# A change to a kernel

A Trainium2 kernel in raw Bass. Each change is traced through the code before it is run; then its result is given, and at the end why.

## The inputs

From the reference program:

~~~python
kernel_name = 'mk_seq_preln_d1_jaxref_r4_f49497'
_drawn_inputs = setup_inputs
def setup_inputs(seed: int=0):
    np.random.seed(seed)
    _w = jnp.asarray
    def _L0_attn_setup():
        import jax, jax.numpy as jnp
        import numpy as np
        D_MODEL = 512
        GN_EPS = 1e-05
        key = jax.random.key(seed)
        ks = jax.random.split(key, 6)
        B, T, D = (4, 512, D_MODEL)
        s = 1.0 / np.sqrt(D)
        return {'x': jax.random.normal(ks[0], (B, T, D), dtype=jnp.float32), 'Wr': jax.random.normal(ks[1], (D, D), dtype=jnp.float32) * s, 'Wk': jax.random.normal(ks[2], (D, D), dtype=jnp.float32) * s, 'Wv': jax.random.normal(ks[3], (D, D), dtype=jnp.float32) * s, 'Wo': jax.random.normal(ks[4], (D, D), dtype=jnp.float32) * s, 'decay': jnp.ones((D,), dtype=jnp.float32) * 0.99, 'gn_weight': jnp.ones((D,), dtype=jnp.float32), 'gn_bias': jnp.zeros((D,), dtype=jnp.float32)}
    _L0_attn_in = _L0_attn_setup()
    def _L0_ffn_setup():
        import jax, jax.numpy as jnp
        import numpy as np
        E = 64
        K = 4
        H = 512
        I = 384
        C = 64
        B, S = (1, 512)
        key = jax.random.key(seed)
        ks = jax.random.split(key, 8)
        sh = 1.0 / np.sqrt(H).astype(np.float32)
        si = 1.0 / np.sqrt(I).astype(np.float32)
        return {'x': jax.random.normal(ks[0], (B, S, H), jnp.float32), 'w_router': jax.random.normal(ks[1], (E, H), jnp.float32) * sh, 'w_gate': jax.random.normal(ks[2], (E, H, I), jnp.float32) * sh, 'w_up': jax.random.normal(ks[3], (E, H, I), jnp.float32) * sh, 'w_down': jax.random.normal(ks[4], (E, I, H), jnp.float32) * si, 'w_sh_gate': jax.random.normal(ks[5], (H, I), jnp.float32) * sh, 'w_sh_up': jax.random.normal(ks[6], (H, I), jnp.float32) * sh, 'w_sh_down': jax.random.normal(ks[7], (I, H), jnp.float32) * si}
    _L0_ffn_in = _L0_ffn_setup()
    _d = {'L0_attn_x': _L0_attn_in['x'], 'L0_attn_Wr': _L0_attn_in['Wr'], 'L0_attn_Wk': _L0_attn_in['Wk'], 'L0_attn_Wv': _L0_attn_in['Wv'], 'L0_attn_Wo': _L0_attn_in['Wo'], 'L0_attn_decay': _L0_attn_in['decay'], 'L0_attn_gn_weight': _L0_attn_in['gn_weight'], 'L0_attn_gn_bias': _L0_attn_in['gn_bias'], 'L0_ffn_w_router': _L0_ffn_in['w_router'], 'L0_ffn_w_gate': _L0_ffn_in['w_gate'], 'L0_ffn_w_up': _L0_ffn_in['w_up'], 'L0_ffn_w_down': _L0_ffn_in['w_down'], 'L0_ffn_w_sh_gate': _L0_ffn_in['w_sh_gate'], 'L0_ffn_w_sh_up': _L0_ffn_in['w_sh_up'], 'L0_ffn_w_sh_down': _L0_ffn_in['w_sh_down']}
    _x0 = _d['L0_attn_x']
    _d['L0_attn_x'] = jax.random.normal(jax.random.fold_in(jax.random.key(seed), 1), (2, 1024, 512), dtype=_x0.dtype)
    del _x0
    return _d
def setup_inputs(seed=0):
    import zlib
    import numpy as np
    out = dict(_drawn_inputs(seed))
    spreads = {'L0_attn_decay': (0.9900000095367432, 0.2),
     'L0_attn_gn_weight': (1.0, 0.2),
     'L0_attn_gn_bias': (0.0, 0.1)}
    factors = {}
    for name, (base, spread) in spreads.items():
        noise = np.random.default_rng([zlib.crc32(name.encode()), seed]).standard_normal(out[name].shape)
        drawn = base * np.exp(spread * noise) if base else spread * noise
        out[name] = jnp.asarray(drawn.astype(out[name].dtype))
    for name, factor in factors.items():
        out[name] = (out[name] * factor).astype(out[name].dtype)
    return out
~~~

## The kernel

This version passes the check below. Parts that the changes do not touch are left out, as marked.

~~~python
from contextlib import ExitStack
import concourse.bass as bass
from concourse import mybir
F32 = mybir.dt.float32
F32R = mybir.dt.float32r
U32 = mybir.dt.uint32
I32 = mybir.dt.int32
BF16 = mybir.dt.bfloat16
ALU = mybir.AluOpType
ACT = mybir.ActivationFunctionType
AX = mybir.AxisListType
P = 128
SEQS, T, D = 2, 1024, 512
TOKENS = SEQS * T
KC = D // P
TILES = T // P
HALF = 512
STEPS = KC * T // HALF
E, TOPK, I, C = 64, 4, 384, 64
IC = I // P
ROW = D + E
# ... lines 22 to 26 left out
W = KC * I
SLOTS = 3
PIECES = 2
FILL = 2 * PIECES * 16
# ... lines 31 to 36 stand in the diff
    xt_dram = nc.dram_tensor("xt_dram", [TOKENS // P, P, D], F32, kind="Internal").ap()
    with ExitStack() as ctx:
        def sem(name):
            return ctx.enter_context(nc.semaphore(name))
        def sem2(name):
            return [sem(f"{name}{u}") for u in range(2)]
        bank = [ctx.enter_context(nc.psum_tensor(f"bank{i}", [P, 512], F32)) for i in range(8)]
        ps_r, ps_k, ps_v, ps_t = bank[0:2], bank[2:4], bank[4:6], bank[6:8]
        ps_y, ps_l, ps_mean = [ps_r[0], ps_v[0], ps_r[1], ps_v[1]], ps_k, ps_k[1]
        ps_g, ps_u, ps_xt, ps_ht, ps_d = bank[0:2], bank[2:4], bank[4], bank[5], bank[6:8]
        ps_tok = ps_ht[:, I:I + P]
        start = (nc.sbuf_base + 63) // 64 * 64
        top = [start]
        def room(size):
            at = top[0]
            top[0] += size
            return at
        def tile(name, shape, dt=F32, at=None):
            size = 4
            for n in shape[1:]:
                size *= n
            return nc.alloc_sbuf_tensor_at(name, shape, dt, offset=room((size + 31) // 32 * 32) if at is None else at)
# ... lines 59 to 68 left out
        wo_at = room(2 * KC * D * 4)
# ... lines 70 to 76 left out
        RING = 4
        ring = [tile(f"ring{i}", [P, D], at=ring_at + i * 2048) for i in range(RING)]
        assert ring_at + RING * 2048 <= top[0]
        xhi_at = room(4 * K4)
        x_hi = tile("x_hi", [P, KC, T], F32R, at=xhi_at)
        scale_at, inv_at, out_at = room(4 * K4), room(4 * K4), room(8 * K4)
        scale, inv = tile("scale", [P, KC, T], at=scale_at), tile("inv", [P, KC, T], at=inv_at)
        out_hi, out_lo = (tile(f"out_{n}", [P, KC, T], F32R, at=out_at + i * 4 * K4) for i, n in enumerate(("hi", "lo")))
        raw = [tile(f"{n}_raw", [P, KC, D], at=out_at + i * 2 * K4) for i, n in enumerate(("wr", "wv", "wk", "wo"))]
        rx_at, vx_at, st_at = room(K4), room(K4), room(K4)
        r_sb = [tile(f"r_sb{u}", [P, HALF], at=rx_at + u * 2048) for u in range(2)]
        v_sb = [tile(f"v_sb{u}", [P, HALF], at=vx_at + u * 2048) for u in range(2)]
        state = [tile(f"state{u}", [P, HALF], at=st_at + u * 2048) for u in range(2)]
        carry = tile("carry", [P, KC])
        row = tile("row", [P, D], at=st_at)
        pos_i = tile("pos_i", [P, T], I32, at=st_at)
        xin_at, xn_at, xw_at = room(K4), room(K4), room(K4)
        xin = [tile(f"xin{u}", [P, D], at=xin_at + u * 2048) for u in range(2)]
        xn = [tile(f"xn{u}", [P, D], at=xn_at + u * 2048) for u in range(2)]
        kv = tile("kv", [P, HALF], at=xw_at)
        x2_second = tile("x2_second", [P, TILES, D], at=inv_at)
        x2 = [ring[n % RING] for n in range(TILES)] + [x2_second[:, n, :] for n in range(TILES)]
        xw_spots = [xw_at, xw_at + 2048, vx_at, vx_at + 2048]
# ... lines 100 to 106 stand in the diff
        rstd = [tile(f"rstd{u}", [P, 1]) for u in range(4)]
        neg_mean = [tile(f"neg_mean{u}", [P, 1]) for u in range(4)]
        shift = [tile(f"shift{u}", [P, 1]) for u in range(4)]
# ... lines 110 to 116 left out
        mask = tile("mask", [P, TILES, E], BF16, at=xn_at)
        wgt = tile("wgt", [P, TILES, E], at=xn_at + 2048)
# ... lines 119 to 121 left out
        cand = tile("cand", [E, 2 * C], at=xin_at + 1024)
        slots = tile("slots", [E, C], at=xin_at + 512)
        bump = tile("bump", [E, C], at=xin_at + 768)
        tok2 = tile("tok2", [E, 2, C], at=xin_at)
# ... lines 126 to 132 left out
        arena_end = top[0]
        top[0] = xhi_at
        sh_sb = tile("sh_sb", [P, 3, W])
# ... lines 136 to 151 stand in the diff
        xg = [[tile(f"xg{r}{u}", [P, ROW], at=wo_at + (2 * r + u) * ROW * 4) for u in range(2)] for r in range(3)]
        assert 6 * ROW * 4 <= 2 * KC * D * 4
        ctx.enter_context(nc.sbuf_tensor("arena", [P, (arena_end - nc.sbuf_base + 3) // 4], F32))
# ... lines 155 to 158 left out
        def down(r, u, e):
            return slot(r, u)[:, e, 2, :].rearrange("p (c n) -> p c n", c=IC)
        sh_gu = [sh_sb[:, w, :].rearrange("p (c n) -> p c n", c=KC) for w in range(2)]
        sh_dn = sh_sb[:, 2, :].rearrange("p (c n) -> p c n", c=IC)
        def fill_matrix(eng, j, r, u, k):
            for e in range(2):
                src = (w_gate, w_up, w_down)[k][bass.ds(j * 4 + (u * 2 + e), 1)].rearrange("a (p c) n -> (a p) (c n)", p=P)
                for h in range(PIECES):
                    cols = slice(h * W // PIECES, (h + 1) * W // PIECES)
                    eng.dma_start(slot(r, u)[:, e, k, cols], src[:, cols]).then_inc(w_full[(2 * r + u) % SLOTS][k], 16)
# ... lines 169 to 177 stand in the diff
        dec_in, vectors_in = sem("dec_in"), sem("vectors_in")
        raw_in = [sem(f"raw_in{i}") for i in range(4)]
        router_in = sem("router_in")
# ... lines 181 to 200 left out
        dve_seq = sem("dve_seq")
# ... lines 202 to 208 left out
        y_ready = sem("y_ready")
        x2_done, xw_ready = sem("x2_done"), sem("xw_ready")
        xw_turned, xwT_ready = sem("xw_turned"), sem("xwT_ready")
        logit_ready, logit_copied = sem("logit_ready"), sem("logit_copied")
        x2_stored, xw_stored, xwT_stored = ([sem(f"{n}{i}") for i in range(4)] for n in ("x2_stored", "xw_stored", "xwT_stored"))
# ... lines 214 to 219 stand in the diff
        tok_ready, tok_turned, idx_ready = sem("tok_ready"), sem("tok_turned"), sem("idx_ready")
        w_full = [[sem(f"w_full{s}_{k}") for k in range(3)] for s in range(SLOTS)]
# ... lines 222 to 224 left out
        g_ready, u_ready, sg_ready, gu_ready, gu_turned, guT_ready, d_ready = (
            [sem(f"{n}{u}") for u in range(3)]
            for n in ("g_ready", "u_ready", "sg_ready", "gu_ready", "gu_turned", "guT_ready", "d_ready"))
        y_out, ym_ready, yS_ready = sem2("y_out"), sem2("ym_ready"), sem("yS_ready")
# ... lines 229 to 231 left out
        added = sem("added")
# ... lines 233 to 243 left out
        class Steps:
            def __init__(self, eng, s):
                self.eng, self.s, self.base, self.n = eng, s, 0, 0
            def then(self, ins, apart=False):
                self.n += 1
                ins.then_inc(self.s, 1)
# ... lines 250 to 256 left out
        def _(sp):
            def load_x(n, place):
                dst, full, _ = place(n)
                sp.dma_start(dst[:, :], x[n * P:(n + 1) * P, :]).then_inc(full, 16)
            def wait(s, v):
                need(sp, s, v)
                if not isinstance(v, int):
                    sp.nop(nofuse=True)
            def load_matrix(j, r, u, k):
# ... lines 266 to 272 stand in the diff
                load_x(n, xin_place)
            sp.dma_start(dec[:, 0, :], decay.rearrange("(p c) -> p c", c=KC)).then_inc(dec_in, 16)
            for n in range(2, 4):
                load_x(n, xin_place)
            for i, w in enumerate((wr, wv, wk)):
                sp.dma_start(raw[i][:, :, :], w.rearrange("(p c) n -> p c n", c=KC)).then_inc(raw_in[i], 16)
            sp.dma_start(gnw_sb[:, :], gn_w.rearrange("(p c) -> p c", c=KC)).then_inc(vectors_in, 16)
            sp.dma_start(gnb_sb[:, :], gn_b.rearrange("(p c) -> p c", c=KC)).then_inc(vectors_in, 16)
            sp.dma_start(raw[3][:, :, :], wo.rearrange("(p c) n -> p c n", c=KC)).then_inc(raw_in[3], 16)
            for n in range(4, 6):
                load_x(n, xin_place)
            sp.dma_start(router_sb[:, :, :], w_router.rearrange("(p c) n -> p c n", c=KC)).then_inc(router_in, 16)
            for n in range(6, TILES + 2):
                sp.wait_ge(xn_ready, n - 6 + 1 if n < TILES else n - TILES + 5)
                load_x(n, xin_place)
            sp.wait_ge(xn_ready, TILES)
            for n in range(RING):
                load_x(n, xc_place)
            for n in range(RING, TILES):
                sp.wait_ge(xn_ready, TILES + n - RING + 1)
                load_x(TILES + n - 2, xin_place)
                sp.wait_ge(x2_stored[n % RING], 16)
                sp.wait_ge(xw_ready, n - RING + 1)
                load_x(n, xc_place)
            for n in range(2 * TILES - 2, 2 * TILES):
                sp.wait_ge(xn_ready, n - 1)
                load_x(n, xin_place)
            sp.wait_ge(vscaled, 2 * STEPS)
            for n in range(TILES, 2 * TILES, 2):
                sp.dma_start(x2_second[:, n - TILES:n - TILES + 2, :],
                             x[n * P:(n + 2) * P, :].rearrange("(a p) m -> p a m", p=P)).then_inc(xc_place(n)[1], 16)
            sp.wait_ge(k_ready, 2 * STEPS)
            sp.wait_ge(out_done, 2 * STEPS)
            for k in range(3):
                load_matrix(0, 0, 0, k)
            for k, w in enumerate((sh_gate, sh_up, sh_down)):
                sp.dma_start(sh_sb[:, k, :], w.rearrange("(p c) n -> p (c n)", p=P)).then_inc(sh_full, 16)
# ... lines 310 to 337 stand in the diff
            for j in range(SHARED - 1, GROUPS):
                group(j, j % 3, last=j == GROUPS - 1, shared=j + 1 < SHARED)
        @block.gpsimd
        def _(pool):
# ... lines 342 to 360 left out
            for i in (0, 2):
                for c in range(KC):
                    if c == 0:
                        pool.wait_ge(hi_ready, i + 1)
                    ins = pool.tensor_tensor(w_lo[i][:, c, :], raw[i][:, c, :], w_hi[i][:, c, :].bitcast(F32), ALU.subtract)
                ins.then_inc(lo_ready, 1)
# ... lines 367 to 383 left out
            def add_row(n):
# ... lines 385 to 388 left out
                pool.tensor_tensor(x2[n][:, :], x2[n][:, :], row[:, :], ALU.add).then_inc(xrow_done, 1)
# ... lines 390 to 449 left out
            def gather(j, r, u):
                need(pool, xg_turned[u], j - 2)
                need(pool, wcol_ready[u], j - 2)
                seq.then(pool.tensor_copy(gidx[r][u][:, :], pair_idx[:, bass.ds(j * 2 + u, 1)]), apart=True)
                pool.indirect_dma_start(out=xg[r][u][:, :], out_offset=None, in_=xw_dram[:, :],
                                        in_offset=bass.IndirectOffsetOnAxis(ap=gidx[r][u][:, :], axis=0),
                                        ).then_inc(xg_full[r][u], 16)
            def add_group(j, thirds, r):
# ... lines 458 to 490 stand in the diff
            add_group(1, 0, 1)
            before = seq.n
            with pool.Fori(0, (GROUPS - 4) // 3) as i:
                seq.loop(i, 6, before)
                for n in range(3):
                    for u in range(2):
                        gather(i * 3 + (n + 4), (n + 4) % 3, u)
# ... lines 498 to 501 left out
            pool.wait_ge(added, landed(GROUPS - 1, (GROUPS - 1) // 3, (GROUPS - 1) % 3, 1))
        @block.scalar
        def _(act):
# ... lines 505 to 512 left out
            def step(s):
# ... lines 514 to 517 left out
                if s == STEPS:
                    act.wait_ge(logit_ready, TILES)
                    for i in range(4):
                        act.wait_ge(xwT_stored[i], 16 * TILES // 4)
# ... lines 522 to 524 left out
                if s == STEPS:
                    act.wait_ge(xw_turned, TILES)
                    for i in range(4):
                        act.wait_ge(xw_stored[i], 16 * TILES // 4)
                act.activation(v_sb[u][:, :], ps_v[u][:, :], ACT.Copy).then_inc(vcopy_done, 1)
            def out_high(s):
# ... lines 531 to 535 left out
                if s == STEPS:
                    act.wait_ge(y_ready, TILES)
# ... lines 538 to 543 left out
                               bias=shift[u][:, :]).then_inc(xn_ready, 1)
            def turned_xw(n):
                b = n // TILES
# ... lines 547 to 564 stand in the diff
            def exponentials(b):
                act.wait_ge(diff_ready, 2 * (b + 1))
                act.activation(wgt[:, :, :], wgt[:, :, :], ACT.Exp).then_inc(exp_done, 1)
# ... lines 568 to 603 left out
                for n in turned_after(s):
                    turned_x(n)
            out_high(STEPS - 1)
# ... lines 607 to 613 stand in the diff
                    turned_x(TILES + 1 + i)
                if i + 2 < TILES:
                    norm_x(TILES + 2 + i, 3 + 2 * i)
            for s in range(STEPS, 2 * STEPS):
                step(s)
                if s > STEPS:
                    out_high(s - 1)
# ... lines 621 to 636 stand in the diff
                act.activation(xT[u][:, :, :], ps_xt[:, :].rearrange("p (c t) -> p c t", c=KC),
                               ACT.Copy).then_inc(xT_ready[u], 1)
            def silu(j, n, u):
                act.wait_ge(g_ready[n], j + 1)
                need(act, gu_ready[n], j)
                act.activation(sg[n][:, :], ps_g[u][:, 0:I], ACT.Silu).then_inc(sg_ready[n], 1)
            def shared_out(t, place):
                act.wait_ge(d_ready[2], t + 1)
                act.activation(yS[:, place, :], ps_d[1][:, :], ACT.Copy).then_inc(yS_ready, 1)
            def group(j, thirds, r, left=LEAD):
                last, shared = left == 0, left >= LEAD
                def pair_out(u):
                    act.wait_ge(d_ready[u], j + 1)
                    need(act, m_ready[u], j)
                    act.activation(y[u][:, :], ps_d[0][:, :], ACT.Copy).then_inc(y_out[u], 1)
                    if left > u:
                        fill_matrix(act, j + 1 + u, (r + 1 + u) % 3, 1 - u, 2)
                if shared:
# ... lines 655 to 662 stand in the diff
                    turned_tokens(j + 1, 0)
                silu(j, 1, 0)
# ... lines 665 to 673 stand in the diff
                act.activation(guT[2][:, :, :], ps_xt[:, 0:I].rearrange("p (c t) -> p c t", c=IC),
                               ACT.Copy).then_inc(guT_ready[2], 1)
# ... lines 676 to 687 stand in the diff
                group(j, 0, j)
            with act.Fori(0, (SHARED - 4) // 3) as i:
                for n in range(3):
                    group(i * 3 + (n + 3), i + 1, n)
            for j in range(SHARED - 1, GROUPS):
                group(j, j // 3, j % 3, left=GROUPS - 1 - j)
        @block.vector
        def _(dve):
            seq = Steps(dve, dve_seq)
            norms = [0, 0]
            def give_variance(var):
                dve.tensor_scalar(var_eps[norms[0] % 4][:, :], var, LN_EPS, None, ALU.add).then_inc(var_ready, 1)
# ... lines 700 to 722 left out
            def x_low(n):
# ... lines 724 to 728 left out
                for k in range(KC):
                    t = slice(i * P, (i + 1) * P)
                    ins = dve.tensor_tensor(x_lo[k][:, t], ps_t[bank_n][:, k * P:(k + 1) * P],
                                            x_hi[:, k, t].bitcast(F32), ALU.subtract)
                ins.then_inc(xlo_ready, 1)
# ... lines 734 to 755 left out
            def partition_variance(b):
# ... lines 757 to 760 left out
                dve.scalar_tensor_tensor(out=gtmp[:, 2:3], in0=gtmp[:, 1:2], scalar=gtmp[:, 1:2], in1=gmv[:, 1:2],
                                         op0=ALU.mult, op1=ALU.add).then_inc(gpart_ready, 1)
# ... lines 763 to 772 left out
            def residual(n):
                dve.wait_ge(y_ready, n + 1)
                dve.wait_ge(xrow_done, n + 1)
                dve.scalar_tensor_tensor(out=x2[n][:, :], in0=ps_y[n % 4][:, :], scalar=grstd[:, :], in1=x2[n][:, :],
                                         op0=ALU.mult, op1=ALU.add).then_inc(x2_done, 1)
                dve.wait_ge(x2_done, n + 1)
                row_stats(x2[n])
            def second_norm(n):
                if 4 <= n < TILES:
                    dve.wait_ge(xw_turned, n - 3)
                    dve.wait_ge(xw_stored[n % 4], 16)
                normalise(x2[n], xw[n]).then_inc(xw_ready, 1)
# ... lines 785 to 787 left out
            def pick(b, h):
                tiles = slice(h * TILES // 2, (h + 1) * TILES // 2)
                dve.wait_ge(logit_copied, b * TILES + tiles.stop)
# ... lines 791 to 797 left out
                dve.tensor_tensor(wgt[:, tiles, :], logits[:, tiles, 0:E],
                                  top8[:, tiles, 0:1].to_broadcast([P, TILES // 2, E]), ALU.subtract).then_inc(diff_ready, 1)
# ... lines 800 to 804 left out
                dve.tensor_scalar(mask[:, tiles, :], logits[:, tiles, 0:E], TAKEN, None, ALU.is_equal).then_inc(mask_ready, 1)
                seq.then(dve.memset(logits[:, tiles, E:], SENTINEL))
            def make_keys(b):
                dve.wait_ge(mask_turned, 2 * (b + 1))
                dve.scalar_tensor_tensor(out=key[:, 0:HALF], in0=ps_t[0][:, :], scalar=MEMBER, in1=ramp[:, :],
                                         op0=ALU.mult, op1=ALU.add).then_inc(keys_made, 1)
                dve.wait_ge(keys_made, b + 1)
            def best_rounds(b, rounds):
                keys = key[:, 0:HALF + b * C]
                for k in rounds:
                    found = best[:, 8 * k:8 * k + 8]
                    if k < C // 8 - 1:
                        seq.then(dve.max(found, keys))
                        seq.then(dve.match_replace(keys, found, keys, -1.0))
                    else:
                        dve.max(found, keys).then_inc(best_ready, 1)
                        dve.wait_ge(best_ready, b + 1)
# ... lines 822 to 849 left out
            for c in range(KC):
                ins = dve.tensor_tensor(w_lo[1][:, c, :], raw[1][:, c, :], w_hi[1][:, c, :].bitcast(F32), ALU.subtract)
            ins.then_inc(v_lo_ready, 1)
# ... lines 853 to 925 left out
            def gated(j, n, u):
                dve.wait_ge(sg_ready[n], j + 1)
                dve.wait_ge(u_ready[n], j + 1)
                need(dve, gu_turned[n], j)
                dve.tensor_tensor(gu[n][:, :], sg[n][:, :], ps_u[u][:, 0:I], ALU.mult).then_inc(gu_ready[n], 1)
            def turn_copy(j, n, src):
                dve.wait_ge(gu_turned[n], j + 1)
                need(dve, d_ready[n], j)
                dve.tensor_copy(guT[n][:, :, :], src[:, 0:I].rearrange("p (c t) -> p c t", c=IC)).then_inc(guT_ready[n], 1)
# ... lines 935 to 944 left out
            pick(1, 1)
            make_keys(1)
# ... lines 947 to 955 stand in the diff
            seq.then(dve.tensor_tensor(slots[:, :], slots[:, :], bump[:, :], ALU.subtract))
            for h in range(2):
                dve.tensor_scalar(tok2[:, h, :], slots[:, :], -1.0, float(TOKENS), ALU.mult, ALU.add).then_inc(tok_ready, 1)
            dve.wait_ge(tok_turned, 1)
            dve.tensor_copy(pair_idx[0:C, :], chunk(ps_g[0][0:C, 0:E], 0, 2)).then_inc(idx_ready, 1)
            dve.tensor_copy(pair_idx[C:P, :], chunk(ps_g[0][C:P, 0:E], 1, 2)).then_inc(idx_ready, 1)
            dve.tensor_copy(pair_tok[0:C, :], chunk(ps_g[0][0:C, 0:E], 0, 2)).then_inc(pair_tok_ready, 1)
# ... lines 963 to 969 stand in the diff
                    dve.wait_ge(added, landed_before(j, thirds, r, u))
                dve.tensor_copy(ym[u][:, :], ps_d[0][:, :]).then_inc(ym_ready[u], 1)
            def same_tokens(j, r, u):
# ... lines 973 to 975 left out
                dve.scalar_tensor_tensor(out=midx[r][u][:, :], in0=twice[:, :], scalar=float(TOKENS), in1=tok_col[u][:, :],
                                         op0=ALU.mult, op1=ALU.add).then_inc(midx_ready[u], 1)
# ... lines 978 to 980 left out
            def group(j, thirds, r, shared=True, first=False):
                for u in range(2):
                    dve.tensor_copy(tok_col[u][:, :], pair_tok[:, bass.ds(j * 2 + u, 1)]).then_inc(tok_col_ready[u], 1)
                    dve.wait_ge(xg_full[r][u], thirds * 16 + 16)
                    dve.tensor_copy(wcol[r][u][0:C, :], xg[r][u][0:C, bass.ds(j * 4 + (D + 2 * u), 1)])
                    dve.tensor_copy(wcol[r][u][C:P, :], xg[r][u][C:P, bass.ds(j * 4 + (D + 2 * u + 1), 1)]).then_inc(wcol_ready[u], 1)
                dve.wait_ge(tok_col_ready[0], j + 1)
                same_tokens(j, r, 0)
                if shared:
                    gated(j + LEAD, 2, 1)
                if not first:
                    merged_out(j - 1, thirds - (r == 0), (r + 2) % 3, 1)
                gated(j, 0, 0)
                if shared:
                    turn_copy(j + LEAD, 2, ps_xt)
                turn_copy(j, 0, ps_ht)
                dve.wait_ge(tok_col_ready[1], j + 1)
                same_tokens(j, r, 1)
                merged_out(j, thirds, r, 0)
                gated(j, 1, 0)
                turn_copy(j, 1, ps_ht)
# ... lines 1002 to 1015 left out
        def _(pe):
            def turn_x(n):
# ... lines 1018 to 1020 left out
                for c in range(KC):
                    ins = pe.transpose(ps_t[bank_n][:, c * P:(c + 1) * P], chunk(xn[n % 2][:, :], c), ident[:, :])
                ins.then_inc(xn_turned, 1)
            def output_rows():
                pe.wait_ge(vectors_in, 16 * 2)
                pe.wait_ge(raw_in[3], 16)
                for ps, vector in ((ps_v[1], gnw_sb), (ps_k[1], gnb_sb)):
                    for c in range(KC):
                        ins = pe.matmul(ps[:, :], vector[:, c:c + 1].to_broadcast([P, P]), raw[3][:, c, :],
                                        start=(c == 0), stop=(c == KC - 1))
                    ins.then_inc(rows_ready, 1)
            def step(s):
# ... lines 1033 to 1039 left out
                for i, (ps, free, ready) in enumerate(((ps_r, sig_done, r_ready), (ps_v, vcopy_done, v_ready),
# ... lines 1041 to 1050 left out
                    for n, (w, xp) in enumerate(parts):
                        ins = pe.matmul(ps[u][:, :], w, xp, start=(n == 0), stop=(n == len(parts) - 1))
                    ins.then_inc(ready, 1)
# ... lines 1054 to 1057 left out
            def project(n):
# ... lines 1059 to 1069 left out
                for m, (o, w) in enumerate(parts):
                    ins = pe.matmul(ps_y[n % 4][:, :], o, w, start=(m == 0), stop=(m == len(parts) - 1))
                ins.then_inc(y_ready, 1)
            def turn_xw(n):
# ... lines 1074 to 1082 left out
                for c in range(KC):
                    ins = pe.transpose(ps_t[bank_n][:, c * P:(c + 1) * P], chunk(xw[n][:, :], c), ident[:, :])
                ins.then_inc(xw_turned, 1)
            def router(n):
# ... lines 1087 to 1091 left out
                for c in range(KC):
                    ins = pe.matmul(ps_l[n % 2][:, 0:E], xwT[n][:, c, :], router_sb[:, c, :],
                                    start=(c == 0), stop=(c == KC - 1))
                ins.then_inc(logit_ready, 1)
            def turn_masks(b, h):
# ... lines 1097 to 1100 left out
                for i in range(TILES // 2):
                    ins = pe.matmul(ps_t[0][h * E:(h + 1) * E, i * P:(i + 1) * P], mask[:, h * (TILES // 2) + i, :],
                                    ident_half[:, :], start=True, stop=True)
                ins.then_inc(mask_turned, 1)
            def move_best(b):
                pe.wait_ge(best_ready, b + 1)
                pe.matmul((ps_t[1], ps_u[0])[b][0:E, 0:C], ident[:, E:P], best[:, :], start=True, stop=True).then_inc(best_moved, 1)
# ... lines 1108 to 1138 left out
            for s in range(STEPS, 2 * STEPS):
# ... lines 1140 to 1143 left out
                if s == STEPS + 4:
                    move_best(0)
            first_projections(1)
            for i in range(TILES, 2 * TILES):
                if i + 4 < 2 * TILES:
                    project(i + 4)
                turn_xw(i)
# ... lines 1151 to 1160 stand in the diff
                ins.then_inc(ready, 1)
            def turn_shared(t):
                pe.wait_ge(gu_ready[2], t + 1)
                if isinstance(t, int) and t < LEAD:
                    need(pe, guT_ready[2], t)
                for c in range(IC):
                    ins = pe.transpose(ps_xt[:, c * P:(c + 1) * P], chunk(gu[2][:, :], c, IC), ident[:, :])
                ins.then_inc(gu_turned[2], 1)
            def down_shared(t):
                pe.wait_ge(guT_ready[2], t + 1)
                need(pe, yS_ready, t)
                for c in range(IC):
                    ins = pe.matmul(ps_d[1][:, :], guT[2][:, c, :], sh_dn[:, c, :],
                                    start=(c == 0), stop=(c == IC - 1))
                ins.then_inc(d_ready[2], 1)
            def turn_tokens(j, thirds, r, u, shared_done):
                pe.wait_ge(xg_full[r][u], thirds * 16 + 16)
                if u == 0:
                    pe.wait_ge(guT_ready[2], shared_done)
                    need(pe, xT_ready[1], j)
                else:
                    pe.wait_ge(xT_ready[0], j + 1)
                for c in range(KC):
                    ins = pe.transpose(ps_xt[:, c * P:(c + 1) * P], chunk(xg[r][u][:, 0:D], c), ident[:, :])
# ... lines 1185 to 1203 stand in the diff
            pe.wait_ge(idx_ready, 2)
            pe.wait_ge(pair_tok_ready, 3)
            def turn_tokens_of_pair(j, u):
                pe.wait_ge(tok_col_ready[u], j + 1)
                need(pe, same_ready[1 - u], j + u)
                pe.matmul(ps_tok[:, :], tok_col[u][:, :].to_broadcast([P, P]), ident[:, :],
                          start=True, stop=True).then_inc(tok_row_ready[u], 1)
            def merge_pair(j, u):
                pe.wait_ge(same_ready[u], j + 1)
                pe.wait_ge(y_out[u], j + 1)
                pe.matmul(ps_d[0][:, :], same[u][:, :], y[u][:, :], start=True, stop=True).then_inc(m_ready[u], 1)
            def group(j, thirds, r, last=False, shared=True, first=False):
                shared_done = j + (LEAD + 1) if shared else SHARED + LEAD
                def weights_in(u, k):
                    pe.wait_ge(w_full[(2 * r + u) % SLOTS][k], thirds * (2 * FILL) + FILL * ((2 * r + u) // SLOTS + 1))
                def gate_and_up(u):
                    pe.wait_ge(xT_ready[u], j + 1)
                    for w, (ps, ready) in enumerate(((ps_g[0], g_ready[u]), (ps_u[0], u_ready[u]))):
                        weights_in(u, w)
                        need(pe, (sg_ready, gu_ready)[w][1 - u], j + u)
                        for c in range(KC):
                            for e in range(2):
                                ins = pe.matmul(ps[e * C:(e + 1) * C, 0:I], xT[u][:, c, e * C:(e + 1) * C],
                                                gate_up(r, u, e, w)[:, c, :], start=(c == 0), stop=(c == KC - 1))
                        ins.then_inc(ready, 1)
                def turn_gated(n):
                    pe.wait_ge(gu_ready[n], j + 1)
                    if n == 0:
                        need(pe, guT_ready[1], j)
                    else:
                        pe.wait_ge(guT_ready[0], j + 1)
                    for c in range(IC):
                        ins = pe.transpose(ps_ht[:, c * P:(c + 1) * P], chunk(gu[n][:, :], c, IC), ident[:, :])
                    ins.then_inc(gu_turned[n], 1)
                def down_pair(u):
                    pe.wait_ge(guT_ready[u], j + 1)
                    weights_in(u, 2)
                    need(pe, ym_ready[1 - u], j + u)
                    for c in range(IC):
                        for e in range(2):
                            ins = pe.matmul(ps_d[0][e * C:(e + 1) * C, :], guT[u][:, c, e * C:(e + 1) * C],
                                            down(r, u, e)[:, c, :], start=(c == 0), stop=(c == IC - 1))
                    ins.then_inc(d_ready[u], 1)
# ... lines 1247 to 1253 stand in the diff
                if not shared:
                    merge_pair(j - 1, 1)
                if shared:
                    pe.wait_ge(xT_ready[1], j + 1)
                    turn_shared(j + LEAD)
                turn_gated(0)
                if shared:
                    down_shared(j + LEAD)
                down_pair(0)
                turn_tokens_of_pair(j, 1)
                if not last:
                    turn_tokens(j + 1, thirds + (r + 1) // 3, (r + 1) % 3, 0, shared_done)
                merge_pair(j, 0)
                gate_and_up(1)
                if not last:
                    turn_tokens(j + 1, thirds + (r + 1) // 3, (r + 1) % 3, 1, shared_done)
                turn_gated(1)
                down_pair(1)
            for u in range(2):
                turn_tokens(0, 0, 0, u, LEAD)
# ... lines 1274 to 1306 left out
~~~

## The check

Each version is built for the chip and then run in the instruction-level simulator with its race detector on. The run must end, and the outputs must be finite and agree with the reference within bounds. A version can fail by a data race, a semaphore race, a deadlock, NaN or inf, wrong values, a read of memory that it has not written, or a refusal by the build. The simulator fills memory that was never written with NaN and refuses most reads of bytes that still belong to an earlier tile.

## Change 1, to the kernel above

~~~diff
--- before.py
+++ after.py
@@ -31,6 +31,7 @@
 ADD = 16
 LEAD = 3
 SHARED = TOKENS // P - LEAD
+LATE = TOKENS // P - LEAD
 def moe_block(nc, x, wr, wk, wv, wo, decay, gn_w, gn_b, w_router, w_gate, w_up, w_down,
               sh_gate, sh_up, sh_down, out):
     xw_dram = nc.dram_tensor("xw_dram", [TOKENS, ROW], F32, kind="Internal").ap()
@@ -100,7 +101,8 @@
         xw_ring = [tile(f"xw_ring{i}", [P, D], at=a) for i, a in enumerate(xw_spots)]
         xw = [xw_ring[n % 4] for n in range(TILES)] + [tile(f"xw{n}", [P, D], at=(xin_at if n < 2 else scale_at) + n * 2048) for n in range(TILES)]
         xwT_ring = [tile(f"xwT{i}", [P, KC, P], at=a) for i, a in enumerate((rx_at, rx_at + 2048, vx_at, vx_at + 2048))]
-        xwT = [xwT_ring[n % 2] for n in range(TILES)] + [xwT_ring[n % 4] for n in range(TILES)]
+        xwT_late = [tile(f"xwT_late{i}", [P, KC, P], at=wo_at + (2 + i) * ROW * 4) for i in range(4)]
+        xwT = [xwT_ring[n % 2] for n in range(TILES)] + xwT_ring + xwT_late
         stats = tile("stats", [P, 6])
         mv = [tile(f"mv{u}", [P, 2]) for u in range(4)]
         var_eps = [tile(f"var_eps{u}", [P, 1]) for u in range(4)]
@@ -136,16 +138,16 @@
         xT = [tile(f"xT{u}", [P, KC, P]) for u in range(2)]
         xS = [tile(f"xS{r}", [P, KC, P], at=wo_at + 6 * ROW * 4 + r * 2048) for r in range(3)]
         assert 6 * ROW * 4 + 3 * 2048 <= 2 * KC * D * 4 + 2 * D * 4
-        sg = [tile(f"sg{n}", [P, I]) for n in range(3)]
-        gu = [tile(f"gu{n}", [P, I]) for n in range(3)]
-        guT = [tile(f"guT{n}", [P, IC, P]) for n in range(3)]
+        sg, gu = ([tile(f"{name}{n}", [P, I], at=None if n < 2 else xw_at + i * I * 4) for n in range(3)]
+                  for i, name in enumerate(("sg", "gu")))
+        guT = [tile(f"guT{n}", [P, IC, P], at=None if n < 2 else st_at + 2048) for n in range(3)]
         y = [tile(f"y{u}", [P, D]) for u in range(2)]
         ym = [tile(f"ym{u}", [P, D]) for u in range(2)]
         same = [tile(f"same{u}", [P, P]) for u in range(2)]
         shared_tok = tile("shared_tok", [P, C])
         yS = tile("yS", [P, 3, D], at=vx_at)
         assert st_at == vx_at + K4
-        assert top[0] <= out_at
+        assert top[0] <= inv_at + (LATE - TILES) * 2048
         w_at.append(out_at)
         assert out_at + 2 * 3 * W * 4 <= vx_at
         w_sb = [tile(f"w_sb{n}", [P, 2, 3, W], at=a) for n, a in enumerate(w_at)]
@@ -169,9 +171,11 @@
         def chunk(ap, c, n=KC):
             return ap.rearrange("p (m c) -> p c m", c=n)[:, c, :]
         def landed(j, thirds, r, u):
-            return (j * 2 + (thirds + (2 if u == 0 else 3 + (r == 2)))) * ADD
+            return (j * 2 + (thirds + (1 if u == 0 else 2 + (r == 2)))) * ADD
         def landed_before(j, thirds, r, u):
             return landed(j - 1, thirds - (r == 0), (r + 2) % 3, u)
+        def turned_stores(i):
+            return 16 * len(range(i, LATE, 4))
         def need(eng, s, v):
             if not isinstance(v, int) or v > 0:
                 eng.wait_ge(s, v)
@@ -214,6 +218,7 @@
         mask_ready, diff_ready, wgt_ready = sem("mask_ready"), sem("diff_ready"), sem("wgt_ready")
         exp_done = sem("exp_done")
         wgt_stored = sem("wgt_stored")
+        late_stored = sem("late_stored")
         masked, sums_ready = sem("masked"), sem("sums_ready")
         mask_turned, keys_made = sem("mask_turned"), sem("keys_made")
         best_ready, best_moved = sem("best_ready"), sem("best_moved")
@@ -266,7 +271,8 @@
                 wait((g_ready, u_ready, d_ready)[k][1 - u], j - 1 + u)
                 fill_matrix(sp, j, r, u, k)
             def load_shared_tile(t, r):
-                wait(u_ready[2], t - 2)
+                if not isinstance(t, int) or t >= 3:
+                    wait(u_ready[2], t + (LEAD - 2))
                 sp.dma_start(xS[r][:, :, :].rearrange("p c t -> p (c t)"),
                              xt_dram[bass.ds(t, 1)].rearrange("a p n -> (a p) n")).then_inc(xS_full[r], 16)
             for n in range(2):
@@ -310,28 +316,28 @@
             for k in range(3):
                 load_matrix(0, 0, 1, k)
             sp.wait_ge(y_ready, 2 * TILES)
+            for k in range(2):
+                load_matrix(1, 1, 0, k)
             sp.wait_ge(row_ready, SEQS)
             for t in range(3):
                 sp.wait_ge(xwT_stored[t], 16)
                 load_shared_tile(t, t)
             sp.wait_ge(logit_ready, 2 * TILES)
             for i in range(4):
-                sp.wait_ge(xwT_stored[i], 16 * SEQS * TILES // 4)
+                sp.wait_ge(xwT_stored[i], turned_stores(i))
+            load_matrix(1, 1, 0, 2)
             def load_even_pair(j, r, matrices=2, shared=True):
                 for k in range(matrices):
                     load_matrix(j, r, 0, k)
                     if k == 0 and shared:
-                        load_shared_tile(j + LEAD, (r + LEAD) % 3)
+                        load_shared_tile(j, r)
             def group(j, r, last=False, shared=True):
                 for k in range(2):
                     load_matrix(j, r, 1, k)
                 if not last:
                     load_even_pair(j + 1, (r + 1) % 3, shared=shared)
-            load_even_pair(1, 1, matrices=3, shared=False)
-            for t in range(3, 5):
-                load_shared_tile(t, t % 3)
             for j in range(1, 3):
-                group(j, j)
+                group(j, j, shared=j == 2)
             with sp.Fori(0, (SHARED - 4) // 3) as i:
                 for n in range(3):
                     group(i * 3 + (n + 3), n)
@@ -458,33 +464,37 @@
                 def add_pair(u, n):
                     pool.wait_ge(midx_ready[u], j + 1)
                     pool.wait_ge(ym_ready[u], j + 1)
-                    pool.wait_ge(added, n)
+                    need(pool, added, n)
                     pool.nop(nofuse=True)
                     pool.indirect_dma_start(out=out[:, :],
                                             out_offset=bass.IndirectOffsetOnAxis(ap=midx[r][u][:, :], axis=0),
                                             in_=ym[u][:, :], in_offset=None,
                                             bounds_check=TOKENS - 1, oob_is_err=False,
                                             compute_op=ALU.add).then_inc(added, ADD)
-                add_pair(0, ADD if isinstance(j, int) and j == 0 else landed_before(j, thirds, r, 1))
+                add_pair(0, 0 if isinstance(j, int) and j == 0 else landed_before(j, thirds, r, 1))
                 if r == 2:
                     tiles = 1 if isinstance(j, int) and j == GROUPS - 2 else 3
                     pool.wait_ge(yS_ready, TOKENS // P if tiles == 1 else j + (LEAD + 1))
                     pool.wait_ge(added, landed(j, thirds, r, 0))
                     pool.nop(nofuse=True)
-                    pool.dma_start(out[bass.ds((j + 1) * P, tiles * P), :].rearrange("(a p) m -> p a m", p=P),
+                    pool.dma_start(out[bass.ds((j - 2) * P, tiles * P), :].rearrange("(a p) m -> p a m", p=P),
                                    yS[:, 0:tiles, :], accum_op=ALU.add).then_inc(added, ADD)
                 add_pair(1, landed(j, thirds, r, 0) + ADD * (r == 2))
             for i in range(4):
-                pool.wait_ge(x2_stored[i], 16 * SEQS * TILES // 4)
                 pool.wait_ge(xw_stored[i], 16 * SEQS * TILES // 4)
             pool.wait_ge(wgt_stored, 16 * SEQS)
             pool.wait_ge(idx_ready, 2)
-            for j in range(3):
+            for u in range(2):
+                gather(0, 0, u)
+            pool.wait_ge(u_ready[2], LEAD)
+            for i in range(4):
+                pool.wait_ge(xwT_stored[i], turned_stores(i))
+            for j in range(1, 3):
                 for u in range(2):
                     gather(j, j, u)
-            pool.wait_ge(yS_ready, LEAD)
-            pool.dma_start(out[0:LEAD * P, :].rearrange("(a p) m -> p a m", p=P), yS[:, :, :],
-                           accum_op=ALU.add).then_inc(added, ADD)
+            for i in range(4):
+                pool.wait_ge(x2_stored[i], turned_stores(i))
+            pool.wait_ge(late_stored, 16 * LEAD)
             add_group(0, 0, 0)
             for u in range(2):
                 gather(3, 0, u)
@@ -547,18 +557,23 @@
                 act.wait_ge(xw_turned, n + 1)
                 if n % TILES == 0:
                     act.wait_ge(outlo_done, (b + 1) * STEPS)
-                last = n - (2 if n < TILES else 4)
-                if 0 <= last and not TILES <= n < TILES + 4:
+                last = n - 2
+                if 0 <= last < TILES - 2:
                     act.wait_ge(logit_ready, last + 1)
                     act.wait_ge(xwT_stored[last % 4], 16 * (last // 4 + 1))
+                if n == TILES + 4:
+                    act.wait_ge(y_ready, 2 * TILES)
                 act.activation(xwT[n][:, :, :], ps_t[n % 2 if b else 0][:, :].rearrange("p (c t) -> p c t", c=KC),
                                ACT.Copy).then_inc(xwT_ready, 1)
-            def store_rows(n):
-                rows = slice(n * P, (n + 1) * P)
+            def store_residual(n):
                 act.wait_ge(x2_done, n + 1)
-                act.dma_start(out[rows, :], x2[n][:, :]).then_inc(x2_stored[n % 4], 16)
+                act.dma_start(out[n * P:(n + 1) * P, :], x2[n][:, :]).then_inc(x2_stored[n % 4], 16)
+            def store_normed(n):
                 act.wait_ge(xw_ready, n + 1)
-                act.dma_start(xw_dram[rows, 0:D], xw[n][:, :]).then_inc(xw_stored[n % 4], 16)
+                act.dma_start(xw_dram[n * P:(n + 1) * P, 0:D], xw[n][:, :]).then_inc(xw_stored[n % 4], 16)
+            def store_late(t):
+                act.wait_ge(yS_ready, t + 1)
+                act.dma_start(out[(LATE + t) * P:(LATE + t + 1) * P, :], x2[LATE + t][:, :]).then_inc(late_stored, 16)
             def store_turned(n):
                 act.wait_ge(xwT_ready, n + 1)
                 act.dma_start(xt_dram[n], xwT[n][:, :, :].rearrange("p c t -> p (c t)")).then_inc(xwT_stored[n % 4], 16)
@@ -607,7 +622,8 @@
             turned_x(TILES)
             norm_x(TILES + 1, 1)
             for i in range(TILES):
-                store_rows(i)
+                store_residual(i)
+                store_normed(i)
                 turned_xw(i)
                 store_turned(i)
                 if i + 1 < TILES:
@@ -621,16 +637,19 @@
                 if s == STEPS + 1:
                     exponentials(0)
             out_high(2 * STEPS - 1)
-            for n in range(TILES, 2 * TILES):
+            for n in range(TILES, TILES + 4):
                 turned_xw(n)
-                if n < TILES + 4:
-                    store_rows(n)
-                    store_turned(n)
+                store_residual(n)
+                store_normed(n)
+                store_turned(n)
             for n in range(TILES + 4, 2 * TILES):
-                if n == 2 * TILES - 2:
-                    exponentials(1)
+                turned_xw(n)
+            for n in range(TILES + 4, 2 * TILES):
+                store_normed(n)
+            exponentials(1)
+            for n in range(TILES + 4, LATE):
+                store_residual(n)
                 store_turned(n)
-                store_rows(n)
             def turned_tokens(j, u):
                 act.wait_ge(xg_turned[u], j + 1)
                 need(act, u_ready[u], j)
@@ -655,8 +674,8 @@
                     silu(j + LEAD, 2, 1)
                 silu(j, 0, 0)
                 if shared:
-                    if r == 0:
-                        act.wait_ge(added, ADD if isinstance(j, int) and j == 0 else (j * 2 + thirds) * ADD)
+                    if r == 0 and not (isinstance(j, int) and j == 0):
+                        act.wait_ge(added, landed(j - 1, thirds - 1, 2, 0) + ADD)
                     shared_out(j + LEAD, r)
                 pair_out(0)
                 if not last:
@@ -665,9 +684,6 @@
                 if not last:
                     turned_tokens(j + 1, 1)
                 pair_out(1)
-            for i in range(4):
-                act.wait_ge(xw_stored[i], 16 * SEQS * TILES // 4)
-                act.wait_ge(xwT_stored[i], 16 * SEQS * TILES // 4)
             def shared_turn_copy(t):
                 act.wait_ge(gu_turned[2], t + 1)
                 need(act, d_ready[2], t)
@@ -676,12 +692,14 @@
             silu(0, 2, 1)
             silu(1, 2, 1)
             shared_turn_copy(0)
-            shared_out(0, 0)
             shared_turn_copy(1)
             silu(2, 2, 1)
-            shared_out(1, 1)
+            store_late(0)
             shared_turn_copy(2)
-            shared_out(2, 2)
+            store_late(1)
+            store_late(2)
+            for i in range(4):
+                act.wait_ge(x2_stored[i], turned_stores(i))
             for u in range(2):
                 turned_tokens(0, u)
             for j in range(3):
@@ -947,9 +965,9 @@
             best_rounds(1, range(2))
             weight_sums(1)
             gated(0, 2, 1)
-            best_rounds(1, range(2, 6))
+            best_rounds(1, range(2, 8))
             gated(1, 2, 1)
-            best_rounds(1, range(6, 8))
+            dve.wait_ge(xw_stored[0], 16 * SEQS * TILES // 4)
             dve.wait_ge(best_moved, 2)
             seq.then(dve.tensor_tensor(slots[:, :], best[0:E, :], ps_u[0][0:E, C - 1::-1], ALU.max))
             seq.then(dve.tensor_scalar(bump[:, :], slots[:, :], MEMBER, MEMBER, ALU.is_ge, ALU.mult))
@@ -963,7 +981,13 @@
             dve.tensor_copy(pair_tok[C:P, :], chunk(ps_g[0][C:P, 0:E], 1, 2)).then_inc(pair_tok_ready, 1)
             dve.memset(twice[:, :], 0.0).then_inc(pair_tok_ready, 1)
             dve.wait_ge(pair_tok_ready, 3)
+            def shared_residual(t):
+                dve.wait_ge(d_ready[2], t + 1)
+                dve.tensor_tensor(x2[LATE + t][:, :], ps_d[1][:, :], x2[LATE + t][:, :], ALU.add).then_inc(yS_ready, 1)
+            shared_residual(0)
             gated(2, 2, 1)
+            shared_residual(1)
+            shared_residual(2)
             def merged_out(j, thirds, r, u):
                 dve.wait_ge(m_ready[u], j + 1)
                 if not isinstance(j, int) or j:
@@ -1151,10 +1175,18 @@
                 if i > TILES:
                     router(i - 1)
             router(2 * TILES - 1)
-            def shared_product(t, thirds, r, w):
+            def late_product(t, w, chunks=range(KC)):
+                ps, ready = ((ps_g[1], g_ready[2]), (ps_u[1], u_ready[2]))[w]
+                need(pe, (sg_ready, gu_ready)[w][2], t)
+                for c in chunks:
+                    ins = pe.matmul(ps[:, 0:I], xwT[LATE + t][:, c, :], sh_gu[w][:, c, :],
+                                    start=(c == 0), stop=(c == KC - 1))
+                if c == KC - 1:
+                    ins.then_inc(ready, 1)
+            def shared_product(j, thirds, r, w):
                 pe.wait_ge(xS_full[r], thirds * 16 + 16)
                 ps, ready = ((ps_g[1], g_ready[2]), (ps_u[1], u_ready[2]))[w]
-                need(pe, (sg_ready, gu_ready)[w][2], t)
+                pe.wait_ge((sg_ready, gu_ready)[w][2], j + LEAD)
                 for c in range(KC):
                     ins = pe.matmul(ps[:, 0:I], xS[r][:, c, :], sh_gu[w][:, c, :],
                                     start=(c == 0), stop=(c == KC - 1))
@@ -1185,19 +1217,20 @@
                 ins.then_inc(xg_turned[u], 1)
             turn_masks(1, 0)
             pe.wait_ge(sh_full, 16 * 3)
-            shared_product(0, 0, 0, 0)
+            late_product(0, 0, range(2))
             turn_masks(1, 1)
-            shared_product(0, 0, 0, 1)
-            shared_product(1, 0, 1, 0)
+            late_product(0, 0, range(2, KC))
+            late_product(0, 1)
+            late_product(1, 0)
             turn_shared(0)
-            shared_product(1, 0, 1, 1)
+            late_product(1, 1)
             down_shared(0)
+            move_best(1)
             turn_shared(1)
-            shared_product(2, 0, 2, 0)
-            move_best(1)
             pe.wait_ge(tok_ready, 2)
             pe.transpose(ps_g[0][:, 0:E], tok2[:, :, :].rearrange("e a s -> e (a s)"), ident[0:E, 0:E]).then_inc(tok_turned, 1)
-            shared_product(2, 0, 2, 1)
+            late_product(2, 0)
+            late_product(2, 1)
             down_shared(1)
             turn_shared(2)
             down_shared(2)
@@ -1247,7 +1280,7 @@
                 turn_tokens_of_pair(j, 0)
                 if shared:
                     for w in range(2):
-                        shared_product(j + LEAD, thirds + (r + LEAD) // 3, (r + LEAD) % 3, w)
+                        shared_product(j, thirds, r, w)
                     if not first:
                         merge_pair(j - 1, 1)
                 gate_and_up(0)
~~~

### Trace

1. Hunks in order.
 - `LATE` = 13. `xwT[8..11]` take ring slots 0..3; `xwT[12..15]` go to `wo_at+(2+i)*ROW*4`.
 - `sg[2]`/`gu[2]` move to `xw_at`, `guT[2]` to `st_at+2048`; the space assert is tightened.
 - `landed` loses one ADD; `turned_stores` and `late_stored` are new.
 - SP loads shared tile j instead of j+LEAD, and moves `load_matrix(1,1,0,...)` earlier.
 - Pool drops the leading `yS` accumulate, shifts the `out` rows and reorders its waits and gathers.
 - ACT splits the row stores, adds `store_late`, and drops its `xw_stored`/`xwT_stored` waits in favour of `x2_stored`.
 - DVE adds `shared_residual` and a wait on `xw_stored[0]`.
 - PE uses `late_product` for tiles 13..15, and `shared_product` takes j.

2. Space. The room from `xhi_at` to `inv_at+5*2048` is 16384+16384+10240 = 43008 bytes. Used: `sh_sb` 18432, `xT` 4096, `sg`/`gu` 6144, `guT` 3072, `y` 4096, `ym` 4096, `same` 1024, `shared_tok` 256, for 41216. The assert holds, and `x2[13..15]` at inv+10240..16384 stay untouched.

3. Count of `added`. Groups 0, 1, 2 give 1,2 / 3,4 / 5, `yS` 6, 7. `landed(2,0,2,0)` = 5 and `landed(2,0,2,1)` = 7; `landed(3,1,0,0)` = 8. ACT at j=3 waits 5+1 = 6, the `yS` add. At j=12 it waits 22+3+1+1 = 27, the `yS` add of group 11. The end wait is 30+5+2 = 37 = 32 pairs + 5 `yS` adds. All agree.

4. Rows of the `yS` add. At j=2 it covers tiles 0..2 with `yS_ready` 6 = 3 late + 3. At j=14 it covers tile 12 with 16 = 3+13. Tiles 13..15 reach `out` through `store_late`, and Pool waits `late_stored` 48 before `add_group(0, 0, 0)`. Correct.

5. Shared tile loads. Tiles 0..2 are loaded early; group 1 on SP loads none; group 2 loads tile 3 into `xS[0]` after `u_ready[2]` >= 4, which is 3 late products plus tile 0's. In the loop t=j+1 runs 4..12. `shared_product` waits `thirds*16+16` on `xS_full[j%3]`, matching tile j. Closed.

6. `turned_stores` gives 64,48,48,48, matching stores n=0..12 on both `x2_stored` and `xwT_stored`.

7. `xwT_late` over `wo` and `xg`. ACT waits `y_ready` 16 at n=12, so the projections have read `wo`. Gathers for j=1,2 wait `u_ready[2]` >= 3 and all of `xwT_stored`. Closed by those lines.

8. Early `load_matrix(1,1,0,k)` for k=0,1. Slot 2 starts at `out_at`; e=1,k=1 ends at byte 30720, inside `out_hi`/`out_lo`, finished at `y_ready` 16. Only k=2 (to 36864) reaches `rx_at`, and it follows the full `xwT_stored` wait.

9. Could the new PE/ACT/DVE order deadlock? PE `turn_shared(0)` needs `gated(0,2,1)`, which needs `silu(0)` and `late_product(0,1)`; both precede. `move_best(1)` needs DVE rounds 2..7, which follow only `gated(0)`. `down_shared(1)` needs `yS_ready` 1 from `shared_residual(0)`, which needs `d_ready[2]` 1 and `tok_turned`; the transpose is issued earlier. `down_shared(2)` needs `shared_residual(1)`. ACT's `store_late(0)` waits only for 1. No cycle.

10. DVE `shared_residual` has one PSUM operand and one SBUF operand, which is legal. Bank 7 is rewritten only after `yS_ready` >= t. `x2[13+t]` was written by DVE itself.

11. New homes. `sg[2]`/`gu[2]` cover `xw_at..+3072`, earlier `kv` and `xw[0,1,4,5]`; ACT's step at STEPS waits for `xw_stored` 32. `guT[2]` starts exactly where `yS` ends (`vx_at`+6144). `tok2`/`slots` lie over `xw[8]`, covered by DVE's wait on `xw_stored[0]` 64. Hidden tiles may also sit at `xw_at`; those lines are left out, and `kv` being live during first-half routing speaks against it.

12. The removed ACT block waited for all `xw_stored` and `xwT_stored` before the first write of `yS`. What replaces it for each overlay?
 - `xT`, `sg`, `gu`, `guT` over `xw[10..15]`: ACT and DVE reach them through `xg_full[0]`, hence Pool's `xw_stored` waits.
 - `y`, `ym`, `same`, `shared_tok` over `x2[8..12]`: ACT's `x2_stored` wait, carried on through `xT_ready`; the first half of `y[0]` lies over `xw[15]` and is ordered through `xg_full[0]` like the tiles above.
 - `yS` at `vx_at` over `xwT_ring[2]` and `[3]`, that is `xwT[10]` and `xwT[11]`: the DMA readers are `xt_dram[n] <- xwT[n]`, counted on `xwT_stored[2]` and `[3]`.

13. First write of `yS[:, 0, :]`: ACT `shared_out(3, 0)` in group 0. Chain back: `d_ready[2]` >= 4 from PE `down_shared(3)`; `guT_ready[2]` 4 from DVE; `shared_product(0)` with `xS_full[0]` 16, whose SP load waits only `xwT_stored[0]` >= 16. `silu(0,0,0)` needs `g_ready[0]` 1, hence `xT_ready[0]`, hence `xg_full[0]`. `gather(0, 0, u)` now sits before Pool's `xwT_stored` waits. Weights for pair (0,0) are loaded before SP's `turned_stores` wait. Group 1's gather, which would carry the order, is read by PE's `turn_tokens(1,...)` only after `down_pair(0)`, and nothing in `shared_out(3, 0)` waits on that.

14. Does ACT's `x2_stored` wait order it? `store_residual(12)` is issued after `store_turned(10)` on the same queue, so the count 64 on `x2_stored[0]` comes from a later DMA. The Trainium skill, on the DMA page, says completion is not FIFO per issuing engine and the dependable order is a DMA's own completion semaphore. So the read of `xwT[10]` by the store and ACT's write to the same 2048 bytes have no ordering wait on the printed lines. For `yS[1]` (group 1) the chain through `gather(1,...)` closes it.

15. Forecast. Counts, tiles, space and progress hold. The fault standing is the unordered store of `xwT[10]` against ACT's first `yS` write, a write after a DMA read. In time the store is probably long finished, so values would be right, and only the race detector would object. If it credits one queue with order, the version would pass. A data race is the likelier result.

Verdict before the run: it fails with a data race (chance of passing: 42 in 100).

### Result

The version passed the check. It also gave the right result on a Trainium2 chip.

## Why change 1 passed

A near version failed with a data race:

~~~text
RaceCondition: Single-core race (core 0)
WRITE(slots_156) without proper synchronization with prior op READ(xw0_105) that updates xw_stored0 to 48, but this WRITE only waited on xw_stored0 >= 32. The prior op is SDMA packets on HWDGE queue of Activation (qActDynamicHW) engines 0,1,2,3,4,5,6,7,8,9,10,11,12,13,14,15 (#25 on engine 0).
Prior Instruction I-1610 : ACT DMACopy wait:S[xw_ready]>=9 out=[dt.float32@xw_dram_set+589824:[[576, 128], [1, 512]]] in=[dt.float32@xw0_105_set:[[512, 128], [1, 512]]] queue=qActDynamicHW mode=Copy oob_is_err=True cce_op=AluOpType.bypass single_packet=False ant_dge_precooked=True  update:S[xw_stored0]+=16
[cut]
~~~

From that version to this one:

~~~diff
--- before.py
+++ after.py
@@ -968,4 +968,5 @@
             best_rounds(1, range(2, 8))
             gated(1, 2, 1)
+            dve.wait_ge(xw_stored[0], 16 * SEQS * TILES // 4)
             dve.wait_ge(best_moved, 2)
             seq.then(dve.tensor_tensor(slots[:, :], best[0:E, :], ps_u[0][0:E, C - 1::-1], ALU.max))
~~~

The easiest place to break is DVE's first write of `slots`. `slots` lies at `xin_at + 512`, inside `xw[8]` at `xin_at`, which ACT's `store_normed(8)` reads by DMA.

In the kernel before the change, ACT waited for every `xw_stored[i]` at 64 before `silu(0, 2, 1)`. DVE's `gated(0, 2, 1)` waits for `sg_ready[2]`, so that wait reached `slots`. The change removes the block, and the new `x2_stored` wait stands after the silus, too late for `slots`.

The added `dve.wait_ge(xw_stored[0], 16 * SEQS * TILES // 4)` restores the order. Tiles 0, 4, 8, 12 bring the semaphore to 16, 32, 48, 64, so 64 covers the store of tile 8. The near version lacks only that line. Its message names the pair: `WRITE(slots_156)` against `READ(xw0_105)`, which brings `xw_stored0` to 48 while the write had waited only for 32.

The deciding rule, from the message and the DMA skill page, is that a compute instruction may rewrite a buffer that an ACT-queue DMA reads only after a completion count that covers that DMA.

The wait cannot deadlock: ACT issues `store_normed(12)` before `silu(0, 2, 1)`, and DVE has already waited for that silu's `sg_ready[2]` in `gated(0, 2, 1)`. The chip run was also right.

The trace in hindsight. Step 14 went wrong: "So the read of `xwT[10]` by the store and ACT's write to the same 2048 bytes have no ordering wait". It used the page's headline that completion is not FIFO without checking the case behind it, a later DMA on fewer engines than the earlier one.

Here both stores move 128 partitions, so each uses 16 engines. The page says each increment lands after every earlier write from that SDMA engine, and that a later descriptor's completion means an earlier one has finished reading. `store_residual(12)` is issued after `store_turned(10)` on the same queue, so `x2_stored[0]` at 64 shows that `xwT[10]` has been read. ACT's wait before its groups therefore orders the `yS` write. The printed shapes and issue order showed this, and the checker's pass agrees. Step 15 and the verdict took over the same false step: the fault they call standing is not there.

Step 11 closed `slots` with the right line, but did not say that the removed ACT block had protected it; step 12's list of overlays omits `slots`.

To carry over. When a block of completion waits is removed, list every overlaid buffer that another engine reached through it and find the new wait for each. Before calling a later DMA's count insufficient, compare the queues, engine counts and issue order of the two DMAs.
